# A change to a kernel

A Trainium2 kernel in raw Bass. Each change is traced through the code before it is run; then its result is given, and at the end why.

## The inputs

From the reference program:

~~~python
kernel_name = 'mk_seq_preln_d1_jaxref_r8_be3f04'
_drawn_inputs = setup_inputs
def setup_inputs(seed: int=0):
    np.random.seed(seed)
    _w = jnp.asarray
    def _L0_attn_setup():
        import jax, jax.numpy as jnp
        import numpy as np
        D_INNER, DT_RANK, D_STATE = (256, 64, 16)
        B_SZ, L = (2, 128)
        key = jax.random.key(seed)
        ks = jax.random.split(key, 4)
        x = jax.random.normal(ks[0], (B_SZ, L, D_INNER), dtype=jnp.float32)
        W_xproj = jax.random.normal(ks[1], (DT_RANK + 2 * D_STATE, D_INNER), dtype=jnp.float32) * (1.0 / np.sqrt(D_INNER))
        W_dt = jax.random.normal(ks[2], (D_INNER, DT_RANK), dtype=jnp.float32) * (1.0 / np.sqrt(DT_RANK))
        b_dt = jax.random.normal(ks[3], (D_INNER,), dtype=jnp.float32) * 0.01
        A_log = jnp.log(jnp.broadcast_to(jnp.arange(1, D_STATE + 1, dtype=jnp.float32), (D_INNER, D_STATE)))
        D = jnp.ones((D_INNER,), dtype=jnp.float32)
        return {'x': x, 'W_xproj': W_xproj, 'W_dt': W_dt, 'b_dt': b_dt, 'A_log': A_log, 'D': D}
    _L0_attn_in = _L0_attn_setup()
    def _L0_ffn_setup():
        import jax, jax.numpy as jnp
        import numpy as np
        B, S, D_IN, D_OUT, E = (4, 128, 256, 256, 32)
        MASK_DENSITY = 0.3
        THRESH = 0.5
        key = jax.random.key(seed)
        k_x, k_w, k_m, k_r = jax.random.split(key, 4)
        x = jax.random.normal(k_x, (B, S, D_IN), dtype=jnp.float32)
        bound = np.sqrt(1.0 / D_IN) * np.sqrt(3.0)
        weight = jax.random.uniform(k_w, (D_OUT, D_IN), minval=-bound, maxval=bound, dtype=jnp.float32)
        scale = jnp.ones((D_OUT,), dtype=jnp.float32)
        expert_masks = (jax.random.uniform(k_m, (E, D_OUT, D_IN)) < MASK_DENSITY).astype(jnp.float32)
        router_w = 0.01 * jax.random.normal(k_r, (E, D_IN), dtype=jnp.float32)
        return {'x': x, 'weight': weight, 'scale': scale, 'expert_masks': expert_masks, 'router_w': router_w}
    _L0_ffn_in = _L0_ffn_setup()
    _d = {'L0_attn_x': _L0_attn_in['x'], 'L0_attn_W_xproj': _L0_attn_in['W_xproj'], 'L0_attn_W_dt': _L0_attn_in['W_dt'], 'L0_attn_b_dt': _L0_attn_in['b_dt'], 'L0_attn_A_log': _L0_attn_in['A_log'], 'L0_attn_D': _L0_attn_in['D'], 'L0_ffn_weight': _L0_ffn_in['weight'], 'L0_ffn_scale': _L0_ffn_in['scale'], 'L0_ffn_expert_masks': _L0_ffn_in['expert_masks'], 'L0_ffn_router_w': _L0_ffn_in['router_w']}
    _x0 = _d['L0_attn_x']
    _d['L0_attn_x'] = jax.random.normal(jax.random.fold_in(jax.random.key(seed), 1), (2, 1024, 256), dtype=_x0.dtype)
    del _x0
    return _d
def setup_inputs(seed=0):
    import zlib
    import numpy as np
    out = dict(_drawn_inputs(seed))
    spreads = {'L0_attn_D': (1.0, 0.2), 'L0_ffn_scale': (1.0, 0.2)}
    factors = {'L0_attn_b_dt': 8.0}
    for name, (base, spread) in spreads.items():
        noise = np.random.default_rng([zlib.crc32(name.encode()), seed]).standard_normal(out[name].shape)
        drawn = base * np.exp(spread * noise) if base else spread * noise
        out[name] = jnp.asarray(drawn.astype(out[name].dtype))
    for name, factor in factors.items():
        out[name] = (out[name] * factor).astype(out[name].dtype)
    return out
~~~

## The kernel

This version passes the check below. Parts that the changes do not touch are left out, as marked.

~~~python
import concourse.bass as bass
from concourse import mybir
from contextlib import ExitStack
P = 128
B, L, D = 2, 1024, 256
R, N = 64, 16
E = 32
T = B * L
TB = T // P
LB = L // P
DH = D // P
HC = 512
LH = L // HC
M = 64
TILES = 64
SLOTS = TILES * M
BLOCKS = SLOTS // P
QUADS = TILES // 4
# ... lines 19 to 27 stand in the diff
def selective_scan_then_routed_ternary_ffn(nc, x, w_xproj, w_dt, b_dt, a_log, d_skip,
                                           weight, scale, masks, router_w, consts, out):
    fp32, fp16, bf16 = mybir.dt.float32, mybir.dt.float16, mybir.dt.bfloat16
# ... lines 31 to 36 stand in the diff
            return ctx.enter_context(nc.sbuf_tensor(name, shape, dt))
        def sem(name):
            return ctx.enter_context(nc.semaphore(name))
        cst = sb("cst", [P, C_END])
        ident = cst[:, C_ID:C_ID + P]
# ... lines 42 to 45 left out
        pick = sb("pick", [96, E], bf16)
# ... lines 47 to 49 left out
        rows = sb("rows", [P, TB, ROW])
        delta_and_u = rows[:, :, :].rearrange("p t c -> p (t c)")
        delta = delta_and_u[:, 0:DH * T].rearrange("p (h l) -> p h l", h=DH)
        u = delta_and_u[:, DH * T:2 * DH * T].rearrange("p (h l) -> p h l", h=DH)
        yT = xn[:, :, :].rearrange("p t d -> p (t d)").rearrange("p (b h l) -> p b h l", b=B, h=DH)
        bdt = sb("bdt", [P, DH])
        dsk = sb("dsk", [P, DH])
        xd = sb("xd", [96, L])
        alog = sb("alog", [P, DH, N])
        a_exp = sb("a_exp", [P, DH, N])
        a_neg = sb("a_neg", [P, DH, N])
# ... lines 61 to 63 left out
        rwT = sb("rwT", [P, DH, E])
        rw_part = sb("rw_part", [P, DH, E])
        rw_mid = sb("rw_mid", [P, DH, E])
        w_nat = sb("w_nat", [P, DH, D])
        wqT = sb("wqT", [P, DH, D], fp16)
        rw_nat = wqT[:, :, :].rearrange("p h o -> p (h o)").bitcast(fp32)[0:E, :]
        diag_d = sb("diag_d", [P, DH, P])
        bc3 = sb("bc3", [96, T], bf16)
# ... lines 72 to 76 left out
        rr = sb("rr", [P, TB])
        rt = sb("rt", [P, TB])
# ... lines 79 to 90 stand in the diff
        flat = "p a l -> p (a l)"
        before = prod[:, :, :].rearrange(flat)
        wx_nat = before[0:96, 1024:1024 + D]
        wd_nat = before[:, 1536:1536 + DH * R].rearrange("p (h r) -> p h r", h=DH)
# ... lines 95 to 101 left out
        after = dA[:, :, :].rearrange(flat)
# ... lines 103 to 105 left out
        past = after[0:TILES, 4 * TB * E:4 * TB * E + E]
# ... lines 107 to 116 stand in the diff
        first = sb("first", [P, TB])
        oh = spare[:, 0:TB * E // 2].bitcast(bf16).rearrange("p (t e) -> p t e", t=TB)
        cnt, cnt_t, ntile, incl, base = (spare[:, TB * E // 2 + n * E:TB * E // 2 + (n + 1) * E] for n in range(5))
# ... lines 120 to 122 left out
        te_f = route[0:TILES, 0, L // 2:L // 2 + 1]
# ... lines 124 to 136 stand in the diff
        s_early = sem("early_weights_loaded")
        s_alog = sem("a_log_loaded")
        s_late = sem("late_weights_loaded")
        s_mask = [sem(f"mask_loaded{j}") for j in range(4)]
        s_zero = sem("zeros_ready")
        s_zeroed = sem("sorted_zeroed")
        s_cast = sem("constants_cast")
        s_wq = sem("ternary_ready")
        s_wps = sem("weights_transposed")
        s_wsb = sem("weights_evacuated")
        s_w2 = sem("second_layer_weights_evacuated")
# ... lines 148 to 155 left out
        s_xnps = sem("xn_transposed")
        s_xnsb = sem("xnT_ready")
        s_xd = sem("projected")
        s_low = sem("xd_ready")
        s_bchi = sem("bc_high_ready")
        s_rest = sem("bc_rest_ready")
        s_bcmid = sem("bc_middle_ready")
        s_bclow = sem("bc_low_ready")
        s_bc3 = sem("bc3_ready")
        s_z = sem("z_ready")
        s_abs = sem("abs_ready")
        s_exp = sem("softplus_exp_ready")
        s_soft = sem("log1p_ready")
        s_delta = sem("delta_ready")
        s_u = sem("u_ready")
        s_diag = sem("diag_ready")
        s_pick = sem("pick_ready")
        s_idbf = sem("bf16_identity_ready")
# ... lines 174 to 181 stand in the diff
        s_prod = sem("product_ready")
        s_sum = sem("product_summed")
        s_mps = sem("mask_transposed")
        s_wt = sem("mask_evacuated")
        s_wm = sem("expert_weights_ready")
        s_yT = sem("yT_ready")
# ... lines 188 to 195 left out
        s_logit = sem("logits_ready")
# ... lines 197 to 212 left out
        s_none = sem("no_token_found")
        s_to = sem("to_token_ready")
        s_ysb = sem("tiles_scaled")
        s_fin = sem("block_finished")
# ... lines 217 to 222 left out
        lanes = slice(R, 96)
        PROMPT = 2
# ... lines 225 to 232 stand in the diff
        HIGH_AT = {8: 0, 10: 1}
# ... lines 234 to 237 left out
        def _(sp):
            for q in range(4):
                sp.dma_start(x_sb[:, 4 * q:4 * q + 4, :], x_v[:, q // 2, 4 * (q % 2):4 * (q % 2) + 4, :]).then_inc(s_x[q], 16)
            sp.dma_start(w_nat[:, :, :], weight.rearrange("(h p) i -> p h i", p=P)).then_inc(s_late, 16)
            sp.dma_start(rw_nat[:, :], router_w).then_inc(s_late, 16)
# ... lines 243 to 261 stand in the diff
                if g >= 4:
                    sp.wait_ge(s_tps, 2 * g - 6)
                    sp.wait_ge(s_fin, 4 * g - 12)
                if g == 0:
                    sp.dma_start(xs_sb[:, 0, 0:2, :], xs_v[0, :, 0:2, :]).then_inc(s_xs0, 16)
                    sp.dma_start(xs_sb[:, 0, 2:4, :], xs_v[0, :, 2:4, :]).then_inc(s_xs[0], 16)
                else:
# ... lines 269 to 275 stand in the diff
            pool.tensor_scalar(w_pos[:, :, :], w_nat[:, :, :], 0.25, None, ALU.is_gt).then_inc(s_sign, 1)
            pool.wait_ge(s_sign, 2)
            pool.tensor_tensor(w_nat[:, :, :], w_pos[:, :, :], w_neg[:, :, :], ALU.subtract).then_inc(s_wq, 1)
            for dh in range(DH):
                pool.tensor_scalar(diag_d[:, dh, :], ident, dsk[:, dh:dh + 1], None, ALU.mult).then_inc(s_diag, 1)
            pool.wait_ge(s_rstd, 2)
# ... lines 282 to 293 stand in the diff
                                   ALU.subtract).then_inc(s_rest, 1)
                pool.wait_ge(s_rest, c + 1)
            def bc_subtract_middle(c):
# ... lines 297 to 320 stand in the diff
                if t % LB == 0:
                    pool.wait_ge(s_topw, t // LB + 1)
                if t >= LB and t % 4 == 0:
# ... lines 324 to 335 left out
        def _(act):
# ... lines 337 to 348 left out
            def xnT_out(b, q, src):
                act.wait_ge(s_xnps, DH * LH * b + q + 1)
                dh, c = q % DH, q // DH
                act.activation(xnT[:, dh, b * L + c * HC:b * L + (c + 1) * HC], src, ACT.Copy).then_inc(s_xnsb, 1)
            def low_out(b, c, src):
                act.wait_ge(s_xd, LH * b + c + 1)
# ... lines 355 to 360 stand in the diff
                bias = bdt[:, dh:dh + 1]
                act.wait_ge(s_z, m + 1)
                if m >= 4:
                    act.wait_ge(s_delta, m - 3)
                act.activation(zb[:, m % 4, :], src, ACT.Identity, bias=bias)
                act.activation(soft[:, m % 4, :], src, ACT.Abs, bias=bias).then_inc(s_abs, 1)
                act.wait_ge(s_abs, m + 1)
                act.activation(soft[:, m % 4, :], soft[:, m % 4, :], ACT.Exp, scale=-1.0).then_inc(s_exp, 1)
                act.wait_ge(s_exp, m + 1)
                act.activation(soft[:, m % 4, :], soft[:, m % 4, :], ACT.Ln, bias=1.0).then_inc(s_soft, 1)
            def bc_move(c, part):
                src = (bc_mid, bc_low)[part]
                act.activation(bc3[32 * part:32 * part + 32, L + c * HC:L + (c + 1) * HC], src[lanes, c, :],
                               ACT.Copy).then_inc(s_bc3, 1)
# ... lines 375 to 384 left out
            rstd_guess(2, slice(LB, TB))
            low_out(0, 1, bank[:, 5, :])
            for m in range(2):
# ... lines 388 to 477 stand in the diff
                               ACT.Copy).then_inc(s_x1, 1)
            def apply(t):
                act.activation(xn[:, t, :], x1[:, t, :], ACT.Identity, scale=rstd[:, t:t + 1],
                               bias=shift[:, t:t + 1]).then_inc(s_xn2, 1)
            def high_part(q):
                act.activation(high_low[:, 4 * q:4 * q + 4, 0:D], xn[:, 4 * q:4 * q + 4, :], ACT.Copy).then_inc(s_hi, 1)
            def exp_of(half):
# ... lines 485 to 491 stand in the diff
                y_out(GROUPS - 1, c)
            rstd_guess(3, slice(0, LB))
# ... lines 494 to 529 left out
        def _(dve):
# ... lines 531 to 583 left out
            def delta_u(m):
                b, dh, c = m // 4, m // 2 % DH, m % 2
                cols = slice(b * L + c * HC, b * L + (c + 1) * HC)
                dve.wait_ge(s_soft, m + 1)
                dve.scalar_tensor_tensor(delta[:, dh, cols], zb[:, m % 4, :], 0.0, soft[:, m % 4, :], ALU.max, ALU.add).then_inc(s_delta, 1)
                dve.wait_ge(s_delta, m + 1)
                dve.tensor_tensor(u[:, dh, cols], delta[:, dh, cols], xnT[:, dh, cols], ALU.mult).then_inc(s_u, 1)
# ... lines 591 to 598 left out
            norm_apply(2, slice(LB, TB), s_xn, apply=POOLED)
            dve.wait_ge(s_amul, 1)
            dve.tensor_scalar(a_neg[:, :, :], a_exp[:, :, :], -1.0, None, ALU.mult).then_inc(s_a, 1)
# ... lines 602 to 638 stand in the diff
                    if t % 2 == 0:
                        dve.wait_ge(s_x1, t // 2 + 1)
                    last = dve.bn_stats(st[:, t, :], x1[:, t, :])
# ... lines 642 to 644 left out
                for t in range(half * LB, half * LB + LB):
                    last = dve.bn_aggr(mv[:, t, :], st[:, t, :])
# ... lines 647 to 672 left out
            def scaled(half):
                t = slice(half * LB, (half + 1) * LB)
                dve.tensor_tensor(diff[:, t, :], diff[:, t, :], rstd[:, t].unsqueeze(2).to_broadcast([P, LB, E]),
                                  ALU.mult).then_inc(s_diffs, 1)
            def weights(half):
# ... lines 678 to 681 left out
                dve.tensor_copy(token[:, t], cst[:, C_TOK + half * LB:C_TOK + (half + 1) * LB]).then_inc(s_topw, 1)
            stats(0, 0)
            stats(0, 1)
# ... lines 685 to 693 stand in the diff
            then_next(dve.tensor_scalar(cnt[:, :], upto[:, TB - 1::TB], float(M - 1), None, ALU.add))
            dve.tensor_tensor(where[:, :, :], bank[:, rank_bank, :].rearrange("p (t e) -> p t e", e=E),
                              upto[:, :].rearrange("p (e t) -> p t e", e=E), ALU.add).then_inc(s_inblk, 1)
# ... lines 697 to 719 left out
            for q in range(Q4 // 2, Q4):
                dve.wait_ge(s_hi, q + 1)
                dve.tensor_tensor(high_low[:, 4 * q:4 * q + 4, D:2 * D], xn[:, 4 * q:4 * q + 4, :],
# ... lines 723 to 731 stand in the diff
                here = slice(2 * f, 2 * f + 2)
# ... lines 733 to 750 stand in the diff
                for s in range(8):
                    finish(i * 8 + s, s, i * 16 + 16, sent=i * 64 + 32 * (s // 4))
        @block.tensor
        def _(pe):
# ... lines 755 to 790 left out
            def prepare(k):
                if k in SOFT_AT:
                    m = SOFT_AT[k]
                    pe.wait_ge(s_abs, m)
                    pe.wait_ge(s_low, LH if m < 4 else B * LH)
                    delta_in(m, w_ps)
                if k in PROJECT_AT:
                    c = PROJECT_AT[k]
                    pe.wait_ge(s_abs, 4)
                    pe.wait_ge(s_low, LH + c)
                    project(1, c, w_ps)
# ... lines 802 to 821 stand in the diff
                for ic in range(DH):
                    for oc in range(DH):
                        mm = pe.transpose(mask_ps[:, ic * D + oc * P:ic * D + (oc + 1) * P],
                                          mask_upper[:, j, oc, ic * P:(ic + 1) * P], ident_bf[:, :])
                mm.then_inc(s_mps, 1)
            def skip_and_residual(g, t):
                b, dh = g // DH, g % DH
                cols = yacc[:, t * P:(t + 1) * P]
                pe.matmul(cols, diag_d[:, dh, :], xnT[:, dh, b * L + t * P:b * L + (t + 1) * P],
                          start=False, stop=False, skip_group_check=True)
                pe.matmul(cols, x_sb[:, b * LB + t, dh * P:(dh + 1) * P], ident,
                          start=False, stop=False, skip_group_check=True)
            def sums(k, j, first=False, last=False, apart=False):
                pe.wait_ge(s_prod, k + 1)
                for c in range(LH):
                    mm = pe.matmul(yacc[:, c * HC:(c + 1) * HC], ident, prod[:, j, c * HC:(c + 1) * HC],
                                   start=first, stop=last, skip_group_check=True)
                    if apart and c == 0:
                        mm.then_inc(s_sum, 1)
                mm.then_inc(s_sum, 1)
            for q in range(DH):
                turn_xn(1, q, bank[:, xn_bank[q], :])
            pe.wait_ge(s_abs, 2)
            for q in range(DH, DH * LH):
# ... lines 846 to 914 stand in the diff
                        blk = 2 * r + t
# ... lines 916 to 945 stand in the diff
            pe.wait_ge(s_oh, 2)
# ... lines 947 to 1024 left out
~~~

## The check

Each version is built for the chip and then run in the instruction-level simulator with its race detector on. The run must end, and the outputs must be finite and agree with the reference within bounds. A version can fail by a data race, a semaphore race, a deadlock, NaN or inf, wrong values, a read of memory that it has not written, or a refusal by the build. The simulator fills memory that was never written with NaN and refuses most reads of bytes that still belong to an earlier tile.

## Change 1, to the kernel above

~~~diff
--- before.py
+++ after.py
@@ -19,9 +19,11 @@
 LOADS = QUADS // 2
 ROW = 2 * D + 2
 RING = 4
+POOL_STATES = (2, 5, 8, 11, 14)
 GROUPS = B * DH
 TURNS = GROUPS * N
 MASK_FROM = N + 4
+SPAN = 2 * D + 2 - D
 SKIP = 2 * T
 EPS = 1e-5
 C_ID, C_TRI, C_ONE, C_RE, C_TILE, C_GO, C_TOK, C_END = 0, 128, 256, 384, 416, 480, 992, 1008
@@ -31,6 +33,7 @@
     i32 = mybir.dt.int32
     ALU, ACT, AX = mybir.AluOpType, mybir.ActivationFunctionType, mybir.AxisListType
     xs = nc.dram_tensor("sorted_tokens", (SLOTS, ROW), fp32, kind="Internal").ap()
+    bc_rows = nc.dram_tensor("bc_rows", (B, 2 * N, L), fp32, kind="Internal").ap()
     ctx = ExitStack()
     with ctx:
         def sb(name, shape, dt=fp32):
@@ -79,12 +82,12 @@
         rstd = sb("rstd", [P, TB])
         shift = sb("shift", [P, TB])
         dA = sb("dA", [P, RING, L])
-        route = sb("route", [P, 2, L])
         xs_sb = sb("xs_sb", [P, 4, 4, ROW])
         h_and_prod = xs_sb[:, :, :, :].rearrange("p s t c -> p (s t c)")
         h = h_and_prod[:, 0:RING * L].rearrange("p (a l) -> p a l", a=RING)
         prod = h_and_prod[:, RING * L:2 * RING * L].rearrange("p (a l) -> p a l", a=RING)
-        cb = sb("cb", [P, 2, L])
+        cb = sb("cb", [P, RING, L])
+        route = cb[:, 2:4, :]
         mask_sb = sb("mask_sb", [P, 4, DH, D])
         mask_upper = mask_sb[:, :, :, :].bitcast(bf16).rearrange("p j h (i w) -> p j h i w", w=2)[:, :, :, :, 1]
         wT = sb("wT", [P, E, DH, D], fp16)
@@ -107,10 +110,10 @@
         xsT = xn[:, :, :].rearrange("p t d -> p (t d)")[:, 0:2 * 2 * 4 * 3 * M // 2].bitcast(fp16).rearrange(
             "p (j b q t) -> p j b q t", j=2, b=2, q=4)
         xsT_tiles = xsT.rearrange("p j b q (s t) -> p j (b q) s t", t=M)
-        y_sb = cb[:, :, :].rearrange("p j (q t d) -> p (j q) t d", t=2, d=D)
+        y_sb = cb[:, 0:2, :].rearrange("p j (q t d) -> p (j q) t d", t=2, d=D)
         high_low = rows[:, :, 0:D].bitcast(fp16)
-        x1 = rows[:, :, D:2 * D]
-        top_w, token = rows[:, :, 2 * D], rows[:, :, 2 * D + 1]
+        x1 = rows[:, :, SPAN:SPAN + D]
+        top_w, token = rows[:, :, SPAN - 2], rows[:, :, SPAN - 1]
         mx = sb("mx", [P, TB])
         se = sb("se", [P, TB])
         spare = route[:, 1, L // 2:L]
@@ -124,13 +127,13 @@
         te = sb("te", [1, TILES], i32)
         no_token = sb("no_token", [P, 8])
         to_token = sb("to_token", [P, 8], i32)
-        zero = sb("zero", [P, ROW // 2])
+        zero = wT[:, E - 4:E, :, :].rearrange("p e h o -> p (e h o)").bitcast(fp32)[:, 0:ROW]
         bank = ctx.enter_context(nc.psum_tensor("bank", [P, 8, HC], fp32))
         yacc = bank[:, 0:2, :].rearrange("p c n -> p (c n)")
         b_ps = [bank[:, 4 - 2 * n:6 - 2 * n, :].rearrange("p c n -> p (c n)") for n in range(2)]
-        c_ps = bank[:, 6, :]
         w_ps = bank[:, 7, :]
-        rw_ps, rw_mid_ps = w_ps[:, 0:DH * E], w_ps[:, DH * E:2 * DH * E]
+        r_ps = bank[:, 6, :]
+        rw_ps, rw_mid_ps = r_ps[:, 0:DH * E], r_ps[:, DH * E:2 * DH * E]
         mask_ps = w_ps[:, 0:DH * D // 2].bitcast(bf16)
         s_x = [sem(f"x_loaded{q}") for q in range(4)]
         s_cst = sem("constants_loaded")
@@ -174,8 +177,10 @@
         s_sign = sem("weight_signs_ready")
         s_dve = sem("dve_step")
         s_bready = sem("b_ready")
-        s_cready = sem("c_ready")
-        s_cevac = sem("c_evacuated")
+        s_dump = sem("bc_rows_written")
+        s_c = [sem(f"c_loaded{j}") for j in range(RING)]
+        s_bload = [sem(f"b_loaded{j}") for j in range(2)]
+        s_gbx = sem("bx_ready_from_gpsimd")
         s_da = sem("decay_ready")
         s_bx = sem("bx_ready")
         s_scan = sem("scan_done")
@@ -225,8 +230,21 @@
         POOLED = TB - 4
         Q4 = TB // 4
         x1_bank = (4, 5, 2, 3, 5, 2, 3, 0)
-        logit_bank = (6, 4)
-        upto_bank, rank_bank, te_bank = 6, 4, 1
+        logit_bank = (6, 7)
+        upto_bank, rank_bank, te_bank = 6, 4, 7
+        sign_ps = bank[:, 1, :]
+        pool_turns = [k for k in range(TURNS) if k % N in POOL_STATES]
+        of_pool = [sum(1 for p in pool_turns if p < k) for k in range(TURNS + 1)]
+        of_dve = [k - of_pool[k] for k in range(TURNS + 1)]
+        masks_done = MASK_FROM + E
+        def b_buffer(k):
+            half = of_pool[k] % 2
+            if k < masks_done:
+                return yT[:, 1, half, :]
+            return mask_sb[:, 2 * half:2 * half + 2, :, :].rearrange("p j h i -> p (j h i)")
+        ROUTER_AT, CENTRE_AT, SIGNS_AT = MASK_FROM, MASK_FROM + 2, MASK_FROM + 4
+        LOGITS_AT = {2 * N + 8 + t: t for t in range(LB)}
+        HALF_LOGITS_AT = {3 * N + 8 + t: t for t in range(LB)}
         SOFT_AT = {1: 2, 4: 3, 11: 4, 13: 5, 15: 6, 17: 7}
         DELTA_AT = {2: 2, 5: 3, 12: 4, 14: 5, 16: 6, 18: 7}
         PROJECT_AT = {7: 0, 9: 1}
@@ -243,19 +261,59 @@
             sp.dma_start(dsk[:, :], d_skip.rearrange("(h p) -> p h", p=P),
                          allow_slow_non_contiguous=True).then_inc(s_late, 16)
             sp.dma_start(scale_bc[:, :], scale.partition_broadcast(P)).then_inc(s_late, 16)
+            def write_bc(b):
+                sp.wait_ge(s_low, LH * (b + 1))
+                sp.dma_start(bc_rows[b, :, :], xd[lanes, :]).then_inc(s_dump, 16)
+            def load_c(k):
+                b, n = k // (DH * N), k % N
+                if k >= RING:
+                    sp.wait_ge(s_prod, k - RING + 1)
+                if k % (DH * N) == 0:
+                    sp.wait_ge(s_dump, 16 * (b + 1))
+                sp.dma_start(cb[:, k % RING, :], bc_rows[b, N + n, :].partition_broadcast(P)).then_inc(s_c[k % RING], 16)
+            def load_b(i):
+                k = pool_turns[i]
+                b, n = k // (DH * N), k % N
+                if i >= 2:
+                    sp.wait_ge(s_scan, pool_turns[i - 2] + 1)
+                if k >= masks_done:
+                    sp.wait_ge(s_mps, E - 2 + 2 * (i % 2))
+                sp.dma_start(b_buffer(k), bc_rows[b, n, :].partition_broadcast(P)).then_inc(s_bload[i % 2], 16)
+            def load_mask(e):
+                if e >= 4:
+                    sp.wait_ge(s_mps, e - 3)
+                sp.dma_start(mask_sb[:, e % 4, :, :], masks[e:e + 1, :, :].rearrange("e (h p) i -> p (e h) i", p=P)
+                             ).then_inc(s_mask[e % 4], 16)
+            def write_zeros(blk):
+                sp.dma_start(xs[blk * P:(blk + 1) * P, :], zero).then_inc(s_zeroed, 16)
+            write_bc(0)
+            load_c(0)
+            load_c(1)
+            if pool_turns:
+                sp.wait_ge(s_xnps, 2 * DH * LH)
+                load_b(0)
+            load_c(2)
+            load_c(3)
+            if pool_turns:
+                load_b(1)
             sp.wait_ge(s_zero, 1)
-            sp.wait_ge(s_scan, 1)
-            sp.dma_start(xs.rearrange("(p t) (a c) -> p (t a) c", p=P, a=2),
-                         zero[:, :].unsqueeze(1).to_broadcast([P, BLOCKS * 2, ROW // 2])).then_inc(s_zeroed, 16)
-            def load_mask(e, j):
-                sp.dma_start(mask_sb[:, j, :, :], masks[bass.ds(e, 1), :, :].rearrange("e (h p) i -> p (e h) i", p=P)
-                             ).then_inc(s_mask[j], 16)
-            for j in range(4):
-                load_mask(j, j)
-            with sp.Fori(1, E // 4) as i:
-                for j in range(4):
-                    sp.wait_ge(s_mps, i * 4 + (j - 3))
-                    load_mask(i * 4 + j, j)
+            for k in range(TURNS):
+                for i in range(2, len(pool_turns)):
+                    if k == max(pool_turns[i - 2], masks_done - 2 + 2 * (i % 2) if pool_turns[i] >= masks_done else 0):
+                        load_b(i)
+                if k + RING < TURNS:
+                    load_c(k + RING)
+                if k < N:
+                    write_zeros(2 * k)
+                    write_zeros(2 * k + 1)
+                if k == N - 4:
+                    write_bc(1)
+                e = k - MASK_FROM + 8
+                if 0 <= e < 4:
+                    load_mask(e)
+                e = k - MASK_FROM + 3
+                if 4 <= e < E:
+                    load_mask(e)
             xs_v = xs.rearrange("(g t p) c -> g p t c", t=4, p=P)
             sp.wait_ge(s_scat, 16 * TB)
             for g in range(LOADS):
@@ -269,7 +327,7 @@
                     sp.dma_start(xs_sb[:, g % 4, :, :], xs_v[g]).then_inc(s_xs[g % 4], 16)
         @block.gpsimd
         def _(pool):
-            pool.memset(zero[:, :], 0.0).then_inc(s_zero, 1)
+            pool.memset(zero, 0.0).then_inc(s_zero, 1)
             pool.wait_ge(s_late, 16 * LATE)
             pool.wait_ge(s_cst, 16)
             pool.tensor_scalar(w_neg[:, :, :], w_nat[:, :, :], -0.25, None, ALU.is_lt).then_inc(s_sign, 1)
@@ -282,12 +340,18 @@
             for t in range(POOLED, TB):
                 pool.tensor_scalar(xn[:, t, :], x_sb[:, t, :], mv[:, t, 0:1], rstd[:, t:t + 1],
                                    ALU.subtract, ALU.mult).then_inc(s_xnpool, 1)
-            def product(k, j, head=False):
-                pool.wait_ge(s_cevac, k * 2 + 2)
+            def bx(k):
+                i, b, dh = of_pool[k], k // (DH * N), k // N % DH
+                pool.wait_ge(s_bload[i % 2], 16 * (i // 2 + 1))
+                pool.wait_ge(s_u, 2 if k < N else 4 if k < 2 * N else 8)
+                pool.tensor_tensor(b_buffer(k), b_buffer(k), u[:, dh, b * L:(b + 1) * L], ALU.mult).then_inc(s_gbx, 1)
+            def product(k):
+                j = k % RING
+                pool.wait_ge(s_c[j], 16 * (k // RING + 1))
                 pool.wait_ge(s_scan, k + 1)
-                if not head:
+                if k >= RING:
                     pool.wait_ge(s_sum, k - 3)
-                pool.tensor_tensor(prod[:, j, :], h[:, j, :], cb[:, j % 2, :], ALU.mult).then_inc(s_prod, 1)
+                pool.tensor_tensor(prod[:, j, :], h[:, j, :], cb[:, j, :], ALU.mult).then_inc(s_prod, 1)
             def bc_subtract_high(c):
                 pool.wait_ge(s_bchi, c + 1)
                 pool.tensor_tensor(bc_rest[lanes, c, :], xd[lanes, c * HC:(c + 1) * HC], bc3[lanes, L + c * HC:L + (c + 1) * HC],
@@ -297,24 +361,23 @@
                 pool.wait_ge(s_bcmid, c + 1)
                 pool.tensor_tensor(bc_low[lanes, c, :], bc_rest[lanes, c, :], bc_mid[lanes, c, :], ALU.subtract).then_inc(s_bclow, 1)
                 pool.wait_ge(s_bclow, c + 1)
-            for k in range(N):
-                product(k, k % RING, head=(k < RING))
+            for k in range(TURNS):
+                if k + 2 in pool_turns:
+                    bx(k + 2)
+                product(k)
                 if k in HIGH_AT or k in MIDDLE_AT:
                     pool.wait_ge(s_prod, k + 1)
                 if k in HIGH_AT:
                     bc_subtract_high(HIGH_AT[k])
                 if k in MIDDLE_AT:
                     bc_subtract_middle(MIDDLE_AT[k])
-            with pool.Fori(N // RING, TURNS // RING) as i:
-                for j in range(RING):
-                    product(i * RING + j, j)
             for q in range(Q4 // 2):
                 pool.wait_ge(s_hi, q + 1)
                 pool.tensor_tensor(high_low[:, 4 * q:4 * q + 4, D:2 * D], xn[:, 4 * q:4 * q + 4, :],
                                    high_low[:, 4 * q:4 * q + 4, 0:D], ALU.subtract).then_inc(s_lo, 1)
             pool.wait_ge(s_lo, Q4 // 2)
             pool.memset(xsT_tiles[:, :, :, 1, :].rearrange("p j a t -> p (j a) t"), 0.0).then_inc(s_pad, 1)
-            pool.wait_ge(s_zeroed, 16)
+            pool.wait_ge(s_zeroed, 16 * BLOCKS)
             for t in range(TB):
                 if t == 0 or t == PROMPT:
                     pool.wait_ge(s_pos, 1 if t == 0 else 2)
@@ -355,6 +418,7 @@
                 if b:
                     act.wait_ge(s_z, DH * LH)
                     act.wait_ge(s_bc3, LH)
+                    act.wait_ge(s_dump, 16)
                 act.activation(xd[:, c * HC:(c + 1) * HC], src[0:96, :], ACT.Copy).then_inc(s_low, 1)
             def soft_part(m, src):
                 dh = m // 2 % DH
@@ -388,90 +452,64 @@
                 soft_part(m, bank[:, m, :])
             for q in range(DH * LH):
                 xnT_out(1, q, bank[:, xn_bank[q], :])
-            def c_row(k, j, c, head=False):
-                if not head and c == 0:
-                    act.wait_ge(s_prod, k - 1)
-                act.wait_ge(s_cready, k * 2 + (c + 1))
-                act.activation(cb[:, j % 2, c * HC:(c + 1) * HC], c_ps, ACT.Copy).then_inc(s_cevac, 1)
             def mask_out(e):
                 act.wait_ge(s_mps, e + 1)
-                act.activation(wT[:, bass.ds(e, 1), :, :].rearrange("p e h o -> p (e h o)"), mask_ps, ACT.Copy).then_inc(s_wt, 1)
-            def decay(g, n, j, k, head=False):
-                if not head:
-                    act.wait_ge(s_scan, k - 3)
-                b, dh = g // DH, g % DH
-                act.activation(dA[:, j, :], delta[:, dh, b * L:(b + 1) * L], ACT.Exp,
-                               scale=a_neg[:, dh, bass.ds(n, 1)]).then_inc(s_da, 1)
+                if e == E - 4:
+                    act.wait_ge(s_zeroed, 16 * BLOCKS)
+                act.activation(wT[:, e, :, :].rearrange("p h o -> p (h o)"), mask_ps, ACT.Copy).then_inc(s_wt, 1)
+            def decay(k):
+                b, dh, n = k // (DH * N), k // N % DH, k % N
+                if k in pool_turns:
+                    to = b_ps[k % 2]
+                    if k >= 2:
+                        act.wait_ge(s_scan, k - 1)
+                else:
+                    to = dA[:, k % RING, :]
+                    if k >= RING:
+                        act.wait_ge(s_scan, k - 3)
+                act.activation(to, delta[:, dh, b * L:(b + 1) * L], ACT.Exp, scale=a_neg[:, dh, n:n + 1]).then_inc(s_da, 1)
             def y_out(g, c=None):
                 act.wait_ge(s_sum, N * (g + 1) if c is None else TURNS + c)
                 cols = slice(0, L) if c is None else slice(c * HC, (c + 1) * HC)
                 act.activation(yT[:, g // DH, g % DH, cols], yacc[:, cols], ACT.Copy).then_inc(s_yT, 1)
-            def turn(g, n, j, k, head=False, mask=None, before=None):
-                c_row(k, j, 0, head=head)
-                if mask is not None:
-                    mask_out(mask)
-                if before is not None:
-                    before()
-                c_row(k, j, 1, head=head)
             act.wait_ge(s_a, 1)
             act.wait_ge(s_delta, 2)
-            decay(0, 0, 0, 0, head=True)
-            for k in range(N):
+            decay(0)
+            for k in range(TURNS):
                 if k + 1 == N:
                     act.wait_ge(s_delta, 4)
-                    decay(1, 0, 0, k + 1)
-                else:
-                    decay(0, k + 1, (k + 1) % RING, k + 1, head=(k + 1 < RING))
-                turn(0, k, k % RING, k, head=(k < 2))
+                if k + 1 == 2 * N:
+                    act.wait_ge(s_delta, B * DH * LH)
+                if k + 1 < TURNS:
+                    decay(k + 1)
+                if 0 <= k - MASK_FROM < E:
+                    mask_out(k - MASK_FROM)
+                if k >= N and k % N == 2:
+                    y_out(k // N - 1)
                 if k in SOFT_AT:
                     soft_part(SOFT_AT[k], w_ps)
                 if k in PROJECT_AT:
                     low_out(1, PROJECT_AT[k], w_ps)
-            for g in range(1, GROUPS):
-                base = g * N
-                for n in range(RING):
-                    k = base + n
-                    decay(g, n + 1, (n + 1) % RING, k + 1)
-                    turn(g, n, n, k, mask=k - MASK_FROM if 0 <= k - MASK_FROM < E else None,
-                         before=(lambda: y_out(g - 1)) if n == 2 else None)
-                    if k in SOFT_AT:
-                        soft_part(SOFT_AT[k], w_ps)
-                    if g == 1 and n >= 2:
-                        if n == 2:
-                            act.wait_ge(s_bcmid, LH)
-                            act.wait_ge(s_bclow, LH)
-                        for part in range(2):
-                            bc_move(n - 2, part)
-                if g == 1:
-                    act.wait_ge(s_delta, B * DH * LH)
-                masked = base + RING - MASK_FROM < E
-                with act.Fori(1, N // RING - 1) as i:
-                    for j in range(RING):
-                        if j + 1 < RING:
-                            decay(g, i * RING + (j + 1), j + 1, i * RING + (base + j + 1))
-                        else:
-                            decay(g, i * RING + RING, 0, i * RING + (base + RING))
-                        turn(g, None, j, i * RING + (base + j), mask=i * RING + (base + j - MASK_FROM) if masked else None)
-                for n in range(N - RING, N):
-                    k = base + n
-                    if n + 1 < N:
-                        decay(g, n + 1, (n + 1) % RING, k + 1)
-                    elif g + 1 < GROUPS:
-                        decay(g + 1, 0, 0, k + 1)
-                    turn(g, n, n % RING, k, mask=k - MASK_FROM if masked else None)
-                    if g + 1 == GROUPS and n == N - RING:
-                        act.wait_ge(s_wps, 2)
-                        act.activation(rwT[:, :, :], rw_ps.rearrange("p (h e) -> p h e", h=DH), ACT.Copy).then_inc(s_w2, 1)
-                        act.activation(rw_part[:, :, :], rw_ps.rearrange("p (h e) -> p h e", h=DH), ACT.Copy,
-                                       scale=-1.0 / D).then_inc(s_w2, 1)
-                    if g + 1 == GROUPS and n == N - 2:
-                        act.wait_ge(s_wps, 3)
-                        act.activation(rw_mid[:, :, :], rw_mid_ps.rearrange("p (h e) -> p h e", h=DH), ACT.Copy).then_inc(s_w2, 1)
+                if k in (N + 2, N + 3):
+                    if k == N + 2:
+                        act.wait_ge(s_bcmid, LH)
+                        act.wait_ge(s_bclow, LH)
+                    for part in range(2):
+                        bc_move(k - N - 2, part)
+                if k == ROUTER_AT + 1:
+                    act.wait_ge(s_wps, 2)
+                    act.activation(rwT[:, :, :], rw_ps.rearrange("p (h e) -> p h e", h=DH), ACT.Copy).then_inc(s_w2, 1)
+                    act.activation(rw_part[:, :, :], rw_ps.rearrange("p (h e) -> p h e", h=DH), ACT.Copy,
+                                   scale=-1.0 / D).then_inc(s_w2, 1)
+                if k == CENTRE_AT + 1:
+                    act.wait_ge(s_wps, 3)
+                    act.activation(rw_mid[:, :, :], rw_mid_ps.rearrange("p (h e) -> p h e", h=DH), ACT.Copy).then_inc(s_w2, 1)
+                if k == SIGNS_AT + 1:
+                    act.wait_ge(s_wps, 4)
+                    act.activation(wqT[:, :, :], r_ps.rearrange("p (h o) -> p h o", h=DH), ACT.Copy).then_inc(s_w2, 1)
             act.activation(ident16[:, :], ident, ACT.Copy).then_inc(s_cast, 1)
             act.activation(tri_bf[:, :], cst[:, C_TRI:C_TRI + P], ACT.Copy).then_inc(s_cast, 1)
             act.activation(ones_bf[:, :], cst[:, C_ONE:C_ONE + P], ACT.Copy).then_inc(s_cast, 1)
-            act.wait_ge(s_wps, 4)
-            act.activation(wqT[:, :, :], w_ps.rearrange("p (h o) -> p h o", h=DH), ACT.Copy).then_inc(s_w2, 1)
             def x1_out(r):
                 act.wait_ge(s_yps, r + 1)
                 act.activation(x1[:, 2 * r:2 * r + 2, :], bank[:, x1_bank[r], :].rearrange("p (t d) -> p t d", d=D),
@@ -485,7 +523,9 @@
                 t = slice(half * LB, (half + 1) * LB)
                 act.wait_ge(s_diffs, half + 1)
                 act.activation(ex[:, t, :], diff[:, t, :], ACT.Exp).then_inc(s_ex, 1)
-            act.wait_ge(s_bx, TURNS)
+            act.wait_ge(s_bx, of_dve[TURNS])
+            if pool_turns:
+                act.wait_ge(s_gbx, len(pool_turns))
             for r in range(4):
                 x1_out(r)
             for c in range(LH):
@@ -602,37 +642,31 @@
             bc_parts()
             for m in range(2):
                 delta_u(m)
-            def scan(g, k, j, head=False):
-                b, dh = g // DH, g % DH
-                dve.wait_ge(s_bready, k + 1)
-                dve.tensor_tensor(b_ps[j % 2], b_ps[j % 2], u[:, dh, b * L:(b + 1) * L], ALU.mult).then_inc(s_bx, 1)
-                dve.wait_ge(s_bx, k + 1)
+            def scan(k):
+                b, dh, j = k // (DH * N), k // N % DH, k % RING
+                if k in pool_turns:
+                    decays, bx = b_ps[k % 2], b_buffer(k)
+                    dve.wait_ge(s_gbx, of_pool[k] + 1)
+                else:
+                    decays, bx = dA[:, j, :], b_ps[k % 2]
+                    dve.wait_ge(s_bready, of_dve[k] + 1)
+                    dve.tensor_tensor(bx, bx, u[:, dh, b * L:(b + 1) * L], ALU.mult).then_inc(s_bx, 1)
+                    dve.wait_ge(s_bx, of_dve[k] + 1)
                 dve.wait_ge(s_da, k + 1)
-                if not head:
+                if k >= RING:
                     dve.wait_ge(s_prod, k - 3)
-                dve.tensor_tensor_scan(h[:, j, :], dA[:, j, :], b_ps[j % 2], 0.0, ALU.mult, ALU.add).then_inc(s_scan, 1)
+                dve.tensor_tensor_scan(h[:, j, :], decays, bx, 0.0, ALU.mult, ALU.add).then_inc(s_scan, 1)
             dve.wait_ge(s_u, 2)
-            for k in range(N):
-                scan(0, k, k % RING, head=(k < RING))
+            for k in range(TURNS):
+                if k % N == 0 and k:
+                    dve.wait_ge(s_u, 4 if k == N else 8)
+                scan(k)
                 if k in DELTA_AT:
                     delta_u(DELTA_AT[k])
                 if k in HIGH_AT:
                     bc_high(HIGH_AT[k])
                 if k in MIDDLE_AT:
                     bc_middle(MIDDLE_AT[k])
-            dve.wait_ge(s_u, 4)
-            for n in range(RING):
-                scan(1, N + n, n)
-                if N + n in DELTA_AT:
-                    delta_u(DELTA_AT[N + n])
-            with dve.Fori(1, N // RING) as i:
-                for j in range(RING):
-                    scan(1, i * RING + (N + j), j)
-            dve.wait_ge(s_u, 8)
-            for g in range(2, GROUPS):
-                with dve.Fori(0, N // RING) as i:
-                    for j in range(RING):
-                        scan(g, i * RING + (g * N + j), j)
             x_wait = False
             def stats(half, first):
                 for t in range(half * LB + first * 4, half * LB + first * 4 + 4):
@@ -685,9 +719,9 @@
             largest(0)
             rstd_and_shift(0)
             one_hot(0)
-            scaled(0)
             largest(1)
             one_hot(1)
+            scaled(0)
             weights(0)
             dve.wait_ge(s_rank, 1)
             then_next(dve.tensor_tensor_scan(upto[:, :], cst[:, C_GO:C_GO + E * TB], bank[:, upto_bank, :], 0.0, ALU.mult, ALU.add))
@@ -723,9 +757,10 @@
                                   high_low[:, 4 * q:4 * q + 4, 0:D], ALU.subtract).then_inc(s_lov, 1)
             dve.wait_ge(s_wt, E)
             dve.wait_ge(s_w2, 4)
+            dve.wait_ge(s_wps, 5)
             for e in range(0, E, 8):
                 eight = wT[:, e:e + 8, :, :].rearrange("p e h o -> p e (h o)")
-                signs = w_ps if e < E // 2 else wqT[:, :, :].rearrange("p h o -> p (h o)")
+                signs = sign_ps if e < E // 2 else wqT[:, :, :].rearrange("p h o -> p (h o)")
                 dve.tensor_tensor(eight, eight, signs.unsqueeze(1).to_broadcast([P, 8, DH * D]), ALU.mult).then_inc(s_wm, 1)
             def finish(q, s, times, sent=None):
                 f, rows_of = s % 4, xs_sb[:, s // 2, 2 * (s % 2):2 * (s % 2) + 2, :]
@@ -733,18 +768,18 @@
                 dve.wait_ge(s_xs0 if s == 0 and sent is None else s_xs[s // 2], times)
                 if sent is not None:
                     dve.wait_ge(s_out[f], sent)
-                dve.tensor_scalar(no_token[:, here], rows_of[:, :, 2 * D + 1], 0.0, float(SKIP), ALU.is_equal, ALU.mult).then_inc(s_none, 1)
+                dve.tensor_scalar(no_token[:, here], rows_of[:, :, SPAN - 1], 0.0, float(SKIP), ALU.is_equal, ALU.mult).then_inc(s_none, 1)
                 dve.wait_ge(s_mm, q + 1)
                 dve.tensor_tensor(y_sb[:, f, :, :], bank[:, 2 + f, :].rearrange("p (t d) -> p t d", t=2),
                                   scale_bc[:, :].unsqueeze(1).to_broadcast([P, 2, D]), ALU.mult).then_inc(s_ysb, 1)
                 dve.wait_ge(s_none, q + 1)
-                dve.scalar_tensor_tensor(to_token[:, here], no_token[:, here], -1.0, rows_of[:, :, 2 * D + 1],
+                dve.scalar_tensor_tensor(to_token[:, here], no_token[:, here], -1.0, rows_of[:, :, SPAN - 1],
                                          ALU.add, ALU.add).then_inc(s_to, 1)
                 dve.wait_ge(s_ysb, q + 1)
                 dve.wait_ge(s_to, q + 1)
                 for blk in range(2):
-                    dve.scalar_tensor_tensor(y_sb[:, f, blk, :], y_sb[:, f, blk, :], rows_of[:, blk, 2 * D:2 * D + 1],
-                                             rows_of[:, blk, D:2 * D], ALU.mult, ALU.add).then_inc(s_fin, 1)
+                    dve.scalar_tensor_tensor(y_sb[:, f, blk, :], y_sb[:, f, blk, :], rows_of[:, blk, SPAN - 2:SPAN - 1],
+                                             rows_of[:, blk, SPAN:SPAN + D], ALU.mult, ALU.add).then_inc(s_fin, 1)
             for s in range(8):
                 finish(s, s, 16, sent=32 if s >= 4 else None)
             with dve.Fori(1, QUADS // 8) as i:
@@ -802,20 +837,21 @@
             pe.wait_ge(s_pick, 1)
             pe.wait_ge(s_idbf, 1)
             pe.wait_ge(s_diag, DH)
-            def b_rows(b, n, j, k, head=False):
-                if not head:
+            def b_rows(k):
+                b, n = k // (DH * N), k % N
+                if k >= 2:
                     pe.wait_ge(s_scan, k - 1)
                 for c in range(LH):
                     cols = slice(b * L + c * HC, b * L + (c + 1) * HC)
-                    mm = pe.matmul(b_ps[j % 2][:, c * HC:(c + 1) * HC], pick[:, bass.ds(n, 1)].to_broadcast([96, P]),
+                    mm = pe.matmul(b_ps[k % 2][:, c * HC:(c + 1) * HC], pick[:, n:n + 1].to_broadcast([96, P]),
                                    bc3[:, cols], start=True, stop=True)
                 mm.then_inc(s_bready, 1)
-            def c_row(b, n, k, c, head=False):
-                cols = slice(b * L + c * HC, b * L + (c + 1) * HC)
-                if not (head and c == 0):
-                    pe.wait_ge(s_cevac, k * 2 + c)
-                pe.matmul(c_ps, pick[:, bass.ds(n + N, 1)].to_broadcast([96, P]), bc3[:, cols],
-                          start=True, stop=True).then_inc(s_cready, 1)
+            def turn_signs(dst):
+                for ic in range(DH):
+                    for oc in range(DH):
+                        mm = pe.transpose(dst[:, ic * D + oc * P:ic * D + (oc + 1) * P],
+                                          w_nat[:, oc, ic * P:(ic + 1) * P], ident)
+                mm.then_inc(s_wps, 1)
             def turn_mask(e, j, times):
                 pe.wait_ge(s_mask[j], times)
                 pe.wait_ge(s_wt, e)
@@ -846,69 +882,54 @@
                 turn_xn(1, q, bank[:, xn_bank[q], :])
             pe.wait_ge(s_bc3, LH)
             pe.wait_ge(s_low, LH)
-            b_rows(0, 0, 0, 0, head=True)
+            b_rows(0)
             pe.wait_ge(s_xnsb, DH * LH + 3)
-            for k in range(N):
-                if k:
-                    b_rows(0, k, k, k, head=(k == 1))
-                c_row(0, k, k, 0, head=(k == 0))
+            def logits(half, t, dh, first):
+                return pe.matmul(bank[:, logit_bank[half], t * E:(t + 1) * E], yT[:, half, dh, t * P:(t + 1) * P],
+                                 rw_mid[:, dh, :], start=first, stop=(dh == DH - 1), skip_group_check=True)
+            for k in range(TURNS):
+                g, n = k // N, k % N
+                if k == 2 * N:
+                    pe.wait_ge(s_bc3, LH + 4)
+                if k and k not in pool_turns:
+                    b_rows(k)
+                if 0 <= k - MASK_FROM < E:
+                    turn_mask(k - MASK_FROM, k % 4, 16 * ((k - MASK_FROM) // 4 + 1))
+                if k >= N and n == 2:
+                    pe.wait_ge(s_yT, g)
                 if k >= 2:
-                    sums(k - 2, (k - 2) % RING, first=(k == 2))
-                if RING <= k < RING + LB:
-                    skip_and_residual(0, k - RING)
-                c_row(0, k, k, 1)
+                    sums(k - 2, (k - 2) % RING, first=(n == 2), last=(n == 1))
+                if RING <= n < RING + LB:
+                    skip_and_residual(g, n - RING)
                 if k == 1:
                     pe.wait_ge(s_xnsb, 2 * DH * LH)
                 prepare(k)
-            for g in range(1, GROUPS):
-                base, b = g * N, g // DH
-                if g == DH:
-                    pe.wait_ge(s_bc3, LH + 4)
-                for n in range(RING):
-                    k = base + n
-                    b_rows(b, n, n, k)
-                    c_row(b, n, k, 0)
-                    if 0 <= k - MASK_FROM < E:
-                        turn_mask(k - MASK_FROM, n, 16 * ((k - MASK_FROM) // 4 + 1))
-                    if n == 2:
-                        pe.wait_ge(s_yT, g)
-                    sums(k - 2, (n - 2) % RING, first=(n == 2), last=(n == 1))
-                    c_row(b, n, k, 1)
-                    prepare(k)
-                if g == 1:
-                    pe.wait_ge(s_abs, B * DH * LH)
-                masked = base + RING - MASK_FROM < E
-                if not masked:
-                    pe.wait_ge(s_wt, E)
-                    pe.wait_ge(s_wq, 1)
+                if k == ROUTER_AT:
                     for dh in range(DH):
                         mm = pe.transpose(rw_ps[:, E * dh:E * dh + E], rw_nat[:, dh * P:(dh + 1) * P], ident[0:E, 0:E])
                     mm.then_inc(s_wps, 1)
-                for n in range(RING, N):
-                    k = base + n
-                    b_rows(b, n, n % RING, k)
-                    c_row(b, n, k, 0)
-                    if masked:
-                        turn_mask(k - MASK_FROM, n % RING, 16 * ((k - MASK_FROM) // 4 + 1))
-                    sums(k - 2, (n - 2) % RING)
-                    if n < RING + LB:
-                        skip_and_residual(g, n - RING)
-                    c_row(b, n, k, 1)
-                    if g + 1 == GROUPS and n == N - 3:
-                        pe.wait_ge(s_w2, 2)
-                        for dh in range(DH):
-                            here = rw_mid_ps[:, E * dh:E * dh + E]
-                            pe.matmul(here, ident, rwT[:, dh, :], start=True, stop=False)
-                            pe.matmul(here, cst[:, C_ONE:C_ONE + P], rw_part[:, 0, :], start=False, stop=False)
-                            mm = pe.matmul(here, cst[:, C_ONE:C_ONE + P], rw_part[:, 1, :], start=False, stop=True)
-                        mm.then_inc(s_wps, 1)
-                    if g + 1 == GROUPS and n == N - 1:
-                        pe.wait_ge(s_w2, 3)
-                        for ic in range(DH):
-                            for oc in range(DH):
-                                mm = pe.transpose(w_ps[:, ic * D + oc * P:ic * D + (oc + 1) * P],
-                                                  w_nat[:, oc, ic * P:(ic + 1) * P], ident)
-                        mm.then_inc(s_wps, 1)
+                if k == CENTRE_AT:
+                    pe.wait_ge(s_w2, 2)
+                    for dh in range(DH):
+                        here = rw_mid_ps[:, E * dh:E * dh + E]
+                        pe.matmul(here, ident, rwT[:, dh, :], start=True, stop=False)
+                        pe.matmul(here, cst[:, C_ONE:C_ONE + P], rw_part[:, 0, :], start=False, stop=False)
+                        mm = pe.matmul(here, cst[:, C_ONE:C_ONE + P], rw_part[:, 1, :], start=False, stop=True)
+                    mm.then_inc(s_wps, 1)
+                if k == SIGNS_AT:
+                    pe.wait_ge(s_w2, 3)
+                    pe.wait_ge(s_wq, 1)
+                    turn_signs(r_ps)
+                if k in LOGITS_AT:
+                    pe.wait_ge(s_w2, 4)
+                    for dh in range(DH):
+                        mm = logits(0, LOGITS_AT[k], dh, first=(dh == 0))
+                    if LOGITS_AT[k] == LB - 1:
+                        mm.then_inc(s_logit, 1)
+                if k in HALF_LOGITS_AT:
+                    pe.wait_ge(s_wt, E)
+                    pe.wait_ge(s_yT, GROUPS - 1)
+                    logits(1, HALF_LOGITS_AT[k], 0, first=(HALF_LOGITS_AT[k] == 0))
             def turn_x1(r):
                 for t in range(2):
                     for dh in range(DH):
@@ -916,30 +937,23 @@
                         mm = pe.transpose(bank[:, x1_bank[r], t * D + dh * P:t * D + (dh + 1) * P],
                                           yT[:, blk // LB, dh, (blk % LB) * P:(blk % LB + 1) * P], ident)
                 mm.then_inc(s_yps, 1)
-            def logits(half, c):
-                for t in range(4 * c, 4 * c + 4):
-                    for dh in range(DH):
-                        mm = pe.matmul(bank[:, logit_bank[half], t * E:(t + 1) * E], yT[:, half, dh, t * P:(t + 1) * P],
-                                       rw_mid[:, dh, :], start=(dh == 0), stop=(dh == DH - 1))
-                return mm
             sums(TURNS - 2, (TURNS - 2) % RING)
             pe.wait_ge(s_scan, TURNS - 1)
             turn_x1(0)
             turn_x1(1)
-            pe.wait_ge(s_cevac, TURNS * LH)
-            logits(0, 0)
             pe.wait_ge(s_scan, TURNS)
             turn_x1(2)
             turn_x1(3)
             sums(TURNS - 1, (TURNS - 1) % RING, last=True, apart=True)
-            logits(0, 1).then_inc(s_logit, 1)
+            for c in range(LH):
+                pe.wait_ge(s_yT, GROUPS + c)
+                for t in range(4 * c, 4 * c + 4):
+                    mm = logits(1, t, 1, first=False)
+            mm.then_inc(s_logit, 1)
             pe.wait_ge(s_x1, 4)
-            pe.wait_ge(s_yT, GROUPS)
-            logits(1, 0)
-            pe.wait_ge(s_yT, GROUPS + 1)
-            logits(1, 1).then_inc(s_logit, 1)
             for r in range(4, 8):
                 turn_x1(r)
+            turn_signs(sign_ps)
             def keep_clock(n, dst):
                 for _ in range(n):
                     pe.matmul(dst, ident16[:, :], wT[:, 0, :, :].rearrange("p h o -> p (h o)"), start=True, stop=True)
~~~

### Trace

1. Hunks in order.
- Constants: `POOL_STATES` and `SPAN` = 258.
- DRAM: new `bc_rows` (2, 32, 1024).
- SBUF: `cb` grows to four slots, with `route = cb[:, 2:4, :]`; `y_sb` takes slots 0 and 1; `x1`, `top_w` and `token` move inside a row; `zero` lies in `wT[:, E-4:E]`.
- PSUM: `c_ps` goes, `r_ps` is bank 6, `sign_ps` bank 1, logits use banks 6 and 7, `te_bank` is 7.
- Semaphores: `s_cready` and `s_cevac` go; `s_dump`, `s_c`, `s_bload` and `s_gbx` come.
- SP: `write_bc`, `load_c`, `load_b`, masks and zeros in one unrolled loop.
- Pool: `bx` and the new `product`.
- ACT: no C evacuation; decays of Pool turns go to `b_ps`; router evacuations move earlier.
- DVE: `scan` has two forms; `scaled(0)` moves; `finish` uses `SPAN`.
- PE: no C rows; router, signs and logits move into the loop.

2. Row layout. `high_low` uses floats 0:256, `top_w` 256, `token` 257, `x1` 258:514. `finish` reads `SPAN - 2`, `SPAN - 1` and `SPAN:SPAN + D`, the same columns. Consistent.

3. Space: `cb` gains 8 KiB per partition, and `route` (8 KiB) and `zero` (1028 bytes) go. Usage falls.

4. `zero` covers 1028 fp16 of `wT`, so parts of experts 28 to 30. Could `mask_out(28)` overwrite it before the zero DMAs have read it? `if e == E - 4: act.wait_ge(s_zeroed, 16 * BLOCKS)` asks for 512. SP issues blocks 2k and 2k+1 for k = 0 to 15, which is 32 DMAs. The sum closes it. Whether early views also lie in `wT` is in left-out lines.

5. The Pool turns are 2, 5, 8, 11, 14, 18, 21, 24, 27, 30, 34, 37, 40, 43, 46, 50, 53, 56, 59, 62. Indices: `pool_turns[8]` = 27, `[10]` = 34, `[16]` = 53. `masks_done` is 52.

6. C ring. `load_c(k)` waits `s_prod` k-3, and `product(k)` waits `s_c[k % 4]` at 16*(k//4+1). For k = 4, slot 0 is refilled only after product 0; for k = 63, slot 3 only after product 59. Each slot has one load in flight, so its count is exact.

7. B buffers. The first loads write `yT[:, 1, ...]`, which is `xn` of batch 1, after `sp.wait_ge(s_xnps, 2 * DH * LH)`, so PE has read those tokens. Turn 46 (index 14) uses half 0; `y_out(2)` at ACT turn 50 writes the same half and waits `s_sum` 48, which follows product 47 and so scan 47. Turn 50 uses half 1, written by `y_out(3)` only after `s_sum` 64. Index 16 goes to mask slots 0 and 1 after `s_mps` 30, index 17 to slots 2 and 3 after 32. These reuses hold.

8. Is each DRAM row written before it is loaded? `write_bc(b)` issues a DMA from `xd` and increments `s_dump`. The only guard before a load is in `load_c`: `if k % (DH * N) == 0: sp.wait_ge(s_dump, 16 * (b + 1))`. For batch 0, `load_c(0)` waits 16 and every other batch-0 load is issued later by SP. Batch 0 holds.

9. Batch 1. SP iteration 12 runs `write_bc(1)`, which waits `s_low` 4 and issues the write of `bc_rows[1]`. `load_c(32)` comes from `load_c(k + RING)` at iteration 28 and waits `s_dump` 32. The first batch-1 `load_b` is index 10, k = 34, b = 1, n = 2. Its trigger is `k == max(pool_turns[i - 2], ...)`, and 34 is below 52, so the value is 27. It is therefore issued at iteration 27, one iteration before the `s_dump` 32 wait.

10. What does `load_b(10)` itself wait for? `sp.wait_ge(s_scan, pool_turns[i - 2] + 1)` is `s_scan` 28, and nothing on `s_dump`. Does scan 27 imply that the write landed? The name is new, so all its waits are in the diff: ACT waits 16 in `low_out`, and SP waits in `load_c`. Neither reaches 32 by then. Later DMAs of SP that are known complete (C rows, masks, zeros) signal other semaphores. The Trainium skill's page on DMA states that two DMAs through the same engine are not ordered, that a later one may read stale data, and that the completion semaphore is the ordering available. So the write of `bc_rows[1, 2, :]` and its read are unordered. The long distance (iterations 12 to 27) makes stale bytes unlikely, but no edge exists. This is a DRAM data race.

11. Can `s_dump` be met by mixed increments? The second write needs `s_low` 4, and `low_out(1, c)` waits `s_dump` 16 first, so the first write is complete before the second starts. No semaphore race there.

12. PE drops `pe.wait_ge(s_abs, B * DH * LH)`. At k = 20 `turn_mask(0)` writes bank 7, last read by `soft_part(7)` at ACT turn 17. `b_rows(20)` waits only `s_scan` 19, and decay 18 is issued before that soft part. However, PE at k = 18 waits `s_yT` 1, which comes from `y_out(0)` at ACT turn 18, after `act.wait_ge(s_abs, m + 1)` of `soft_part(7)`. That line closes it.

13. Pool-turn decays write `b_ps[k % 2]` after `s_scan` k-1, so scan k-2 has finished with those banks; PE skips `b_rows` there, and `b_rows(k+2)` waits `s_scan` k+1. The scan has one PSUM input in either form. `of_dve` and `of_pool` index `s_bx`, `s_bready` and `s_gbx` correctly: turn 3 has `of_dve` 2 and waits 3.

14. Router. `s_wps` goes 2, 3, 4 at turns 20, 22, 24; ACT evacuates at 21, 23, 25; `s_w2` reaches 4. `rw_nat` shares `wqT`, overwritten only after `s_wps` 4, which follows its transposes. Logits of half 0 start at turn 40 in bank 6 after `s_w2` 4. Half 1 starts at turn 56 in bank 7 after `s_wt` 32; its one `start=True` clears the bank's bits, so tiles 1 to 7 overwrite, and dh = 1 accumulates afterwards. The PSUM page's rule supports that sequence.

15. `route` now shares slots 2 and 3 of `cb`. `one_hot(0)` writes slot 3, read by product 63. `s_logit` 1 now comes at turn 47 and orders nothing there. `rstd_guess(3, ...)` follows `y_out(GROUPS - 1, c)` on ACT, which waits `s_sum` 64 and thus product 63; the wait inside `rstd_and_shift` is left out, so this stays undecided.

16. Progress. SP iteration 12 waits `s_low` 4, produced at ACT turn 9, while C rows through turn 15 are already issued. At iteration 50 `load_b(16)` needs PE turn 49, and at 52 `load_b(17)` needs PE turn 51. No cycle appears.

17. Weighing: the certain missing edge is between `write_bc(1)` and `load_b(10)`, present on every schedule because no wait covers it. Values would probably be right in time, so the expected failure is the detector's report on `bc_rows`. The remaining doubt is whether the detector counts two DMAs of one issuing queue as ordered. Forecast: a data race.

Verdict before the run: it fails with a data race (chance of passing: 30 in 100).

### Result

The version passed the check. It also gave the right result on a Trainium2 chip.

## Why change 1 passed

A near version deadlocked:

~~~text
DeadlockException: Deadlock detected!
simulate(): machine quiescent with 18 timeline(s) still parked — deadlock:
  core 0 I-1171: parked on SemWait { wait: SyncWait { sync_type: semaphore, id: 161, ant_name: Some("mask_transposed"), wait_mode: sem_ge_imm, wait_value: Some(30), wait_reg: None }, receive_overhead_ns: 8 }
  core 0 I-1711: parked on SemWait { wait: SyncWait { sync_type: semaphore, id: 147, ant_name: Some("b_ready"), wait_mode: sem_ge_imm, wait_value: Some(36), wait_reg: None }, receive_overhead_ns: 7 }
[cut]
~~~

From that version to this one:

~~~diff
--- before.py
+++ after.py
@@ -128,5 +128,5 @@
         no_token = sb("no_token", [P, 8])
         to_token = sb("to_token", [P, 8], i32)
-        zero = sb("zero", [P, SPAN])
+        zero = wT[:, E - 4:E, :, :].rearrange("p e h o -> p (e h o)").bitcast(fp32)[:, 0:ROW]
         bank = ctx.enter_context(nc.psum_tensor("bank", [P, 8, HC], fp32))
         yacc = bank[:, 0:2, :].rearrange("p c n -> p (c n)")
@@ -286,5 +286,5 @@
                              ).then_inc(s_mask[e % 4], 16)
             def write_zeros(blk):
-                sp.dma_start(xs[blk * P:(blk + 1) * P, 0:SPAN], zero[:, :]).then_inc(s_zeroed, 16)
+                sp.dma_start(xs[blk * P:(blk + 1) * P, :], zero).then_inc(s_zeroed, 16)
             write_bc(0)
             load_c(0)
@@ -299,4 +299,7 @@
             sp.wait_ge(s_zero, 1)
             for k in range(TURNS):
+                for i in range(2, len(pool_turns)):
+                    if k == max(pool_turns[i - 2], masks_done - 2 + 2 * (i % 2) if pool_turns[i] >= masks_done else 0):
+                        load_b(i)
                 if k + RING < TURNS:
                     load_c(k + RING)
@@ -306,6 +309,4 @@
                 if k == N - 4:
                     write_bc(1)
-                if k in pool_turns and of_pool[k] + 2 < len(pool_turns):
-                    load_b(of_pool[k] + 2)
                 e = k - MASK_FROM + 8
                 if 0 <= e < 4:
@@ -327,5 +328,5 @@
         @block.gpsimd
         def _(pool):
-            pool.memset(zero[:, :], 0.0).then_inc(s_zero, 1)
+            pool.memset(zero, 0.0).then_inc(s_zero, 1)
             pool.wait_ge(s_late, 16 * LATE)
             pool.wait_ge(s_cst, 16)
@@ -454,4 +455,6 @@
             def mask_out(e):
                 act.wait_ge(s_mps, e + 1)
+                if e == E - 4:
+                    act.wait_ge(s_zeroed, 16 * BLOCKS)
                 act.activation(wT[:, e, :, :].rearrange("p h o -> p (h o)"), mask_ps, ACT.Copy).then_inc(s_wt, 1)
             def decay(k):
~~~

The tightest place is mask-buffer reuse by `load_b(16)`, turn 53. It waits `s_mps` 30, so mask 29 must have been transposed, and mask 29 is itself loaded by SP at k = 46.

The near version issued `load_b(of_pool[k] + 2)` at k = 46, ahead of `load_mask(29)` in the same iteration. SP parks on `mask_transposed` 30. PE then likely waits for mask 29 in turn 49, so `b_rows(51)`, the 36th, never comes. DVE parks on `b_ready` 36. Both numbers match the message.

Here `if k == max(pool_turns[i - 2], masks_done - 2 + 2 * (i % 2) ...)` puts index 16 at 50 and index 17 at 52. `load_mask(31)` goes out at 48, so every needed mask is already queued.

`bc_rows[1]` holds through a longer chain. `load_b(10)` waits `s_scan` 28; scan 27 waits `s_prod` 24; product 23 waits `s_c[3]` 96, which `load_c(23)` completes. That load follows `write_bc(1)` on SP. By the DMA page's rule both spread over all 16 engines (32 and 128 rows), and a semaphore increment lands only after every earlier write of its engine. How the detector credits this is not printed.

The trace in hindsight. Step 10 went wrong. It dismissed later complete DMAs because they "signal other semaphores", and read the page as giving no order beyond a DMA's own semaphore. The same page calls the increment a strongly ordered write across an engine's queues. Following `dve.wait_ge(s_prod, k - 3)` to `pool.wait_ge(s_c[j], 16 * (k // RING + 1))` would have reached `load_c(23)`, issued at iteration 19, after the write at 12. Step 17 repeated the claim as "certain".

Step 16 said "C rows through turn 15"; iteration 12 issues `load_c(16)` before `write_bc(1)`, so it is through 16. It also closed the two late B loads without placing `load_mask(29)` to `load_mask(31)` in SP's order, which was the real deadlock risk; its conclusion was right.

Step 15 left the `route` reuse open, so it closes nothing there.

To carry over. When one queue both loads a buffer and waits for its consumer, list the queue's order and check that every load the wait depends on stands ahead of it. Before calling two HWDGE DMAs unordered, look for a later awaited DMA from the same issuer on all the same engines, whose increments land after the earlier writes.
